# Re-timing of the context split, transposed-input copies and second feed-forward matmul, with layer-norm scratch moved from the hidden buffer to the gate buffers

A Trainium2 kernel in raw Bass, reviewed for correctness before it was run.

## The reference

~~~python
import numpy as np
import jax
import jax.numpy as jnp
def _softmax(x, axis=-1):
    return jax.nn.softmax(x, axis=axis)
def _gelu(x):
    return jax.nn.gelu(x, approximate=True)
def _silu(x):
    return jax.nn.silu(x)
def _sigmoid(x):
    return jax.nn.sigmoid(x)
def _layernorm(x, axis=-1, eps=1e-05):
    m = jnp.mean(x, axis=axis, keepdims=True)
    v = jnp.var(x, axis=axis, keepdims=True)
    return (x - m) / jnp.sqrt(v + eps)
def _scatter_add(tgt, idx, src, axis=0):
    return tgt.at[idx].add(src)
def _segment_sum(src, seg, n):
    return jax.ops.segment_sum(src, seg, n)
kernel_name = 'mk_xattn_ffn_d1_seqx_r4_8d5bec'
def setup_inputs(seed: int=0):
    np.random.seed(seed)
    _w = jnp.asarray
    def _rec_inputs():
        import jax
        import jax.numpy as jnp
        _rk = jax.random.key(seed)
        x = -0.000125 + 0.9999 * jax.random.normal(jax.random.fold_in(_rk, 1), (64, 128, 256), jnp.float32)
        _lenS = 128 - jax.random.randint(jax.random.fold_in(_rk, 7), (64,), 0, max(1, 128 // 4) + 1, jnp.int32)
        _lenS2 = 128 - jax.random.randint(jax.random.fold_in(_rk, 8), (64,), 0, max(1, 128 // 4) + 1, jnp.int32)
        _ctx_768P = jax.random.normal(jax.random.fold_in(_rk, 11), (64, 16, 192), jnp.float32)
        _ctx_768c = jax.random.dirichlet(jax.random.fold_in(_rk, 511), 0.3 * jnp.ones((16,), jnp.float32), (64, 128))
        _ctx_768t = jnp.einsum('bsk,bkd->bsd', _ctx_768c, _ctx_768P)
        _ctx_768t = _ctx_768t * jax.lax.rsqrt(jnp.mean(jnp.square(_ctx_768t)) + 1e-12) * 0.953939
        ctx_768 = 0.00243539 + 0.99952 * (_ctx_768t + 0.3 * jax.random.normal(jax.random.fold_in(_rk, 611), (64, 128, 192), jnp.float32))
        return (x, ctx_768)
    x, ctx_768 = _rec_inputs()
    def _L0_xattn_setup():
        import jax, jax.numpy as jnp
        import numpy as np
        HEADS = 16
        DIM_HEAD = 64
        RANK = 32
        LORA_W = 1.0
        IPA_SCALE = 1.0
        IPA_TOKENS = 4
        SCALE = DIM_HEAD ** (-0.5)
        def _split_heads(t):
            b, n, _ = t.shape
            return t.reshape(b, n, HEADS, DIM_HEAD).transpose(0, 2, 1, 3)
        def _merge_heads(t):
            b, h, n, d = t.shape
            return t.transpose(0, 2, 1, 3).reshape(b, n, h * d)
        def _attention(q_in, k_in, v_in):
            q = _split_heads(q_in)
            k = _split_heads(k_in)
            v = _split_heads(v_in)
            s = jnp.einsum('bhid,bhjd->bhij', q, k) * SCALE
            p = jax.nn.softmax(s, axis=-1)
            o = jnp.einsum('bhij,bhjd->bhid', p, v)
            return _merge_heads(o)
        def _lora(t, down, up, alpha):
            return t @ down @ up * (LORA_W * alpha[0] / RANK)
        key = jax.random.key(seed)
        ks = jax.random.split(key, 20)
        B, N, QD, CD, ID = (8, 1024, 256, 192, HEADS * DIM_HEAD)
        CTX = 77 + IPA_TOKENS
        s = 0.02
        return {'x': jax.random.normal(ks[0], (B, N, QD), jnp.float32), 'context': jax.random.normal(ks[1], (B, CTX, CD), jnp.float32), 'Wq': jax.random.normal(ks[2], (QD, ID), jnp.float32) * s, 'Wk': jax.random.normal(ks[3], (CD, ID), jnp.float32) * s, 'Wv': jax.random.normal(ks[4], (CD, ID), jnp.float32) * s, 'Wo': jax.random.normal(ks[5], (ID, QD), jnp.float32) * s, 'bo': jnp.zeros((QD,), jnp.float32), 'q_down': jax.random.normal(ks[6], (QD, RANK), jnp.float32) * s, 'q_up': jax.random.normal(ks[7], (RANK, ID), jnp.float32) * s, 'q_alpha': jnp.ones((1,), jnp.float32) * RANK, 'k_down': jax.random.normal(ks[8], (CD, RANK), jnp.float32) * s, 'k_up': jax.random.normal(ks[9], (RANK, ID), jnp.float32) * s, 'k_alpha': jnp.ones((1,), jnp.float32) * RANK, 'v_down': jax.random.normal(ks[10], (CD, RANK), jnp.float32) * s, 'v_up': jax.random.normal(ks[11], (RANK, ID), jnp.float32) * s, 'v_alpha': jnp.ones((1,), jnp.float32) * RANK, 'o_down': jax.random.normal(ks[12], (ID, RANK), jnp.float32) * s, 'o_up': jax.random.normal(ks[13], (RANK, QD), jnp.float32) * s, 'o_alpha': jnp.ones((1,), jnp.float32) * RANK, 'Wk_ipa': jax.random.normal(ks[14], (CD, ID), jnp.float32) * s, 'Wv_ipa': jax.random.normal(ks[15], (CD, ID), jnp.float32) * s}
    _L0_xattn_all = _L0_xattn_setup()
    _L0_xattn_in = {k: v for k, v in _L0_xattn_all.items() if k in ('Wq', 'Wk', 'Wv', 'Wo', 'bo', 'q_down', 'q_up', 'q_alpha', 'k_down', 'k_up', 'k_alpha', 'v_down', 'v_up', 'v_alpha', 'o_down', 'o_up', 'o_alpha', 'Wk_ipa', 'Wv_ipa')}
    del _L0_xattn_all
    def _L0_ffn_setup():
        import jax, jax.numpy as jnp
        import numpy as np
        B, S, D_MODEL, D_HIDDEN = (4, 512, 256, 1024)
        def act_quant(x):
            scale = 127.0 / jnp.clip(jnp.max(jnp.abs(x), axis=-1, keepdims=True), 1e-05)
            return jnp.clip(jnp.round(x * scale), -128, 127) / scale
        def weight_quant(w):
            scale = 1.0 / jnp.clip(jnp.mean(jnp.abs(w)), 1e-05)
            return jnp.clip(jnp.round(w * scale), -1, 1) / scale
        def bit_linear(x, w):
            xq = x + jax.lax.stop_gradient(act_quant(x) - x)
            wq = w + jax.lax.stop_gradient(weight_quant(w) - w)
            return jnp.einsum('bsd,hd->bsh', xq, wq)
        def depthwise_conv1d(x_bcl, w, b):
            y = jax.lax.conv_general_dilated(x_bcl, w, window_strides=(1,), padding=[(1, 1)], dimension_numbers=('NCH', 'OIH', 'NCH'), feature_group_count=x_bcl.shape[1])
            return y + b[None, :, None]
        key = jax.random.key(seed)
        ks = jax.random.split(key, 5)
        lim1 = 1.0 / np.sqrt(D_MODEL)
        lim2 = 1.0 / np.sqrt(D_HIDDEN)
        limc = 1.0 / np.sqrt(3.0)
        return {'x': jax.random.normal(ks[0], (B, S, D_MODEL), dtype=jnp.float32), 'w1': jax.random.uniform(ks[1], (D_HIDDEN, D_MODEL), jnp.float32, -lim1, lim1), 'conv_w': jax.random.uniform(ks[2], (D_HIDDEN, 1, 3), jnp.float32, -limc, limc), 'conv_b': jax.random.uniform(ks[3], (D_HIDDEN,), jnp.float32, -limc, limc), 'w2': jax.random.uniform(ks[4], (D_MODEL, D_HIDDEN), jnp.float32, -lim2, lim2)}
    _L0_ffn_all = _L0_ffn_setup()
    _L0_ffn_in = {k: v for k, v in _L0_ffn_all.items() if k in ('w1', 'conv_w', 'conv_b', 'w2')}
    del _L0_ffn_all
    return {'x': x, 'ctx_768': ctx_768, 'L0_xattn_Wq': _L0_xattn_in['Wq'], 'L0_xattn_Wk': _L0_xattn_in['Wk'], 'L0_xattn_Wv': _L0_xattn_in['Wv'], 'L0_xattn_Wo': _L0_xattn_in['Wo'], 'L0_xattn_bo': _L0_xattn_in['bo'], 'L0_xattn_q_down': _L0_xattn_in['q_down'], 'L0_xattn_q_up': _L0_xattn_in['q_up'], 'L0_xattn_q_alpha': _L0_xattn_in['q_alpha'], 'L0_xattn_k_down': _L0_xattn_in['k_down'], 'L0_xattn_k_up': _L0_xattn_in['k_up'], 'L0_xattn_k_alpha': _L0_xattn_in['k_alpha'], 'L0_xattn_v_down': _L0_xattn_in['v_down'], 'L0_xattn_v_up': _L0_xattn_in['v_up'], 'L0_xattn_v_alpha': _L0_xattn_in['v_alpha'], 'L0_xattn_o_down': _L0_xattn_in['o_down'], 'L0_xattn_o_up': _L0_xattn_in['o_up'], 'L0_xattn_o_alpha': _L0_xattn_in['o_alpha'], 'L0_xattn_Wk_ipa': _L0_xattn_in['Wk_ipa'], 'L0_xattn_Wv_ipa': _L0_xattn_in['Wv_ipa'], 'L0_ffn_w1': _L0_ffn_in['w1'], 'L0_ffn_conv_w': _L0_ffn_in['conv_w'], 'L0_ffn_conv_b': _L0_ffn_in['conv_b'], 'L0_ffn_w2': _L0_ffn_in['w2']}
def reference(x, ctx_768, L0_xattn_Wq, L0_xattn_Wk, L0_xattn_Wv, L0_xattn_Wo, L0_xattn_bo, L0_xattn_q_down, L0_xattn_q_up, L0_xattn_q_alpha, L0_xattn_k_down, L0_xattn_k_up, L0_xattn_k_alpha, L0_xattn_v_down, L0_xattn_v_up, L0_xattn_v_alpha, L0_xattn_o_down, L0_xattn_o_up, L0_xattn_o_alpha, L0_xattn_Wk_ipa, L0_xattn_Wv_ipa, L0_ffn_w1, L0_ffn_conv_w, L0_ffn_conv_b, L0_ffn_w2):
    import jax
    import jax.numpy as jnp
    def _L0_xattn_ref(x, context, Wq, Wk, Wv, Wo, bo, q_down, q_up, q_alpha, k_down, k_up, k_alpha, v_down, v_up, v_alpha, o_down, o_up, o_alpha, Wk_ipa, Wv_ipa):
        import jax, jax.numpy as jnp
        import numpy as np
        HEADS = 16
        DIM_HEAD = 64
        RANK = 32
        LORA_W = 1.0
        IPA_SCALE = 1.0
        IPA_TOKENS = 4
        SCALE = DIM_HEAD ** (-0.5)
        def _split_heads(t):
            b, n, _ = t.shape
            return t.reshape(b, n, HEADS, DIM_HEAD).transpose(0, 2, 1, 3)
        def _merge_heads(t):
            b, h, n, d = t.shape
            return t.transpose(0, 2, 1, 3).reshape(b, n, h * d)
        def _attention(q_in, k_in, v_in):
            q = _split_heads(q_in)
            k = _split_heads(k_in)
            v = _split_heads(v_in)
            s = jnp.einsum('bhid,bhjd->bhij', q, k) * SCALE
            p = jax.nn.softmax(s, axis=-1)
            o = jnp.einsum('bhij,bhjd->bhid', p, v)
            return _merge_heads(o)
        def _lora(t, down, up, alpha):
            return t @ down @ up * (LORA_W * alpha[0] / RANK)
        q_in = x @ Wq + _lora(x, q_down, q_up, q_alpha)
        end = context.shape[1] - IPA_TOKENS
        org_ctx = context[:, :end, :]
        ipa_ctx = context[:, end:, :]
        k_in = org_ctx @ Wk + _lora(org_ctx, k_down, k_up, k_alpha)
        v_in = org_ctx @ Wv + _lora(org_ctx, v_down, v_up, v_alpha)
        out = _attention(q_in, k_in, v_in)
        ipa_k = ipa_ctx @ Wk_ipa
        ipa_v = ipa_ctx @ Wv_ipa
        out_ipa = _attention(q_in, ipa_k, ipa_v)
        out = out + IPA_SCALE * out_ipa
        return out @ Wo + bo + _lora(out, o_down, o_up, o_alpha)
    def _L0_ffn_ref(x, w1, conv_w, conv_b, w2):
        import jax, jax.numpy as jnp
        import numpy as np
        B, S, D_MODEL, D_HIDDEN = (4, 512, 256, 1024)
        def act_quant(x):
            scale = 127.0 / jnp.clip(jnp.max(jnp.abs(x), axis=-1, keepdims=True), 1e-05)
            return jnp.clip(jnp.round(x * scale), -128, 127) / scale
        def weight_quant(w):
            scale = 1.0 / jnp.clip(jnp.mean(jnp.abs(w)), 1e-05)
            return jnp.clip(jnp.round(w * scale), -1, 1) / scale
        def bit_linear(x, w):
            xq = x + jax.lax.stop_gradient(act_quant(x) - x)
            wq = w + jax.lax.stop_gradient(weight_quant(w) - w)
            return jnp.einsum('bsd,hd->bsh', xq, wq)
        def depthwise_conv1d(x_bcl, w, b):
            y = jax.lax.conv_general_dilated(x_bcl, w, window_strides=(1,), padding=[(1, 1)], dimension_numbers=('NCH', 'OIH', 'NCH'), feature_group_count=x_bcl.shape[1])
            return y + b[None, :, None]
        h = bit_linear(x, w1)
        h = depthwise_conv1d(h.transpose(0, 2, 1), conv_w, conv_b)
        h = h.transpose(0, 2, 1)
        h = jax.nn.silu(h)
        return bit_linear(h, w2)
    x = x + _L0_xattn_ref(_layernorm(x, axis=-1), ctx_768, L0_xattn_Wq, L0_xattn_Wk, L0_xattn_Wv, L0_xattn_Wo, L0_xattn_bo, L0_xattn_q_down, L0_xattn_q_up, L0_xattn_q_alpha, L0_xattn_k_down, L0_xattn_k_up, L0_xattn_k_alpha, L0_xattn_v_down, L0_xattn_v_up, L0_xattn_v_alpha, L0_xattn_o_down, L0_xattn_o_up, L0_xattn_o_alpha, L0_xattn_Wk_ipa, L0_xattn_Wv_ipa)
    x = x + _L0_ffn_ref(_layernorm(x, axis=-1), L0_ffn_w1, L0_ffn_conv_w, L0_ffn_conv_b, L0_ffn_w2)
    return x
_drawn_inputs = setup_inputs
def setup_inputs(seed=0):
    import zlib
    import numpy as np
    out = dict(_drawn_inputs(seed))
    spreads = {'L0_xattn_bo': (0.0, 0.1)}
    factors = {'L0_xattn_Wq': 8.0,
     'L0_xattn_Wk': 8.0,
     'L0_xattn_q_down': 8.0,
     'L0_xattn_q_up': 8.0,
     'L0_xattn_k_down': 8.0,
     'L0_xattn_k_up': 8.0,
     'L0_xattn_v_down': 5.707,
     'L0_xattn_v_up': 5.564,
     'L0_xattn_o_down': 3.418,
     'L0_xattn_o_up': 3.394,
     'L0_xattn_Wk_ipa': 8.0}
    for name, (base, spread) in spreads.items():
        noise = np.random.default_rng([zlib.crc32(name.encode()), seed]).standard_normal(out[name].shape)
        drawn = base * np.exp(spread * noise) if base else spread * noise
        out[name] = jnp.asarray(drawn.astype(out[name].dtype))
    for name, factor in factors.items():
        out[name] = (out[name] * factor).astype(out[name].dtype)
    return out
~~~

## The kernel before

This version passed the check below.

Parts that the change does not touch are left out, as marked.

~~~python
from contextlib import ExitStack
import concourse.bass as bass
from concourse import mybir
F32 = mybir.dt.float32
F32R = mybir.dt.float32r
BF16 = mybir.dt.bfloat16
ALU = mybir.AluOpType
ACT = mybir.ActivationFunctionType
AX = mybir.AxisListType
P = 128
SEQS, TOK, DM = 64, 128, 256
CD = 192
CH = CD // 2
HEADS, DH = 16, 64
ID = HEADS * DH
RANK = 32
IPA = 4
ORG = TOK - IPA
HID = 1024
NB = 4
GROUPS = SEQS // NB
T = NB * TOK
PAIRS = HEADS // 2
QUADS = HEADS // 4
CHUNKS = QUADS * NB
HALVES = 2 * CHUNKS
CT = HID // P
LN_EPS = 1e-5
CLIP = 1e-5
MAGIC = 12582912.0
UNITS = 2 + 6 * QUADS
U_Q, U_K, U_V = (0, 3), (1, 4), (2, 5)
N_STATS, N_VAR, N_POW, N_NORM = 0, 3, 4, 6
N_XT = 8
N_CIN = 7
N_CSPLIT = 8
N_KI = 10
N_Q, N_K, N_V = (10, 14), (11, 15), (13, 16)
N_QUAD = (0, 8, 15, 23)
TERNARY = 5
TERNARY_SUM = TERNARY + 4
M_FIN = 2
M_SCALE = 1
EARLY_HALVES = N_XT + 2
M_X2 = (4, 7)
M_STATS = 7
M_POW, M_NORM = 9, 9
M_QT, M_BC1 = 13, 14
M_F1 = 15
M_TILE = (0, 1, 2, 4, 5, 6, 8, 9)
M_LAG = (1, 1, 2, 3, 3)
M_HOFF = 4
M_HMAX = M_F1 + M_TILE[-1] + M_HOFF
M_HT, M_BC2 = M_HMAX + 2, M_HMAX + 4
M_Q2 = M_HMAX + 5
M_F2 = (M_HMAX + 8, M_HMAX + 10)
M_COPY = M_Q2 + 2
Q2_DVE = CT - CT // 4
FINISH_HALVES = M_F2[1] + M_FIN + 1
class At:
    def __init__(self, off, reg=None, lo=None, hi=None):
        self.off, self.reg = off, reg
        self.lo, self.hi = (off, off) if reg is None else (lo, hi)
    def shift(self, k):
        return At(self.off + k, self.reg, self.lo + k, self.hi + k)
    def exists(self, first=0):
        return self.lo >= first and self.hi < GROUPS
    def count(self, per, k):
        return per * self.off + k if self.reg is None else self.reg * per + (per * self.off + k)
def chunk_at(g, s):
    return (g.shift(-1), s + CHUNKS) if s < 0 else (g, s)
def quad_at(n):
    return N_QUAD.index(n) if n in N_QUAD else None
def tile_at(n):
    return M_TILE.index(n) if n in M_TILE else -1
def need(eng, sem, value):
    if isinstance(value, int) and value <= 0:
        return
    eng.wait_ge(sem, value)
def run_groups(eng, steps):
    for g in (0, 1):
        for n in range(HALVES):
            steps(At(g), n)
    with eng.Fori(2, GROUPS - 1) as reg:
        for n in range(HALVES):
            steps(At(0, reg, 2, GROUPS - 2), n)
    for g in (GROUPS - 1, GROUPS, GROUPS + 1):
        for n in range(HALVES):
            steps(At(g), n)
def program(nc, x, ctxT, cipaT, Wq, Wk, Wv, Wo, bo, q_downT, q_up, k_downT, k_up, v_downT, v_up, o_downT, o_up,
            alphas, Wk_ipa, Wv_ipa, w1T, conv_w, conv_b, w2T, out):
    with ExitStack() as ctx:
        def sb(name, shape, dt=F32):
            return ctx.enter_context(nc.sbuf_tensor(name, shape, dt))
        def sem(name):
            return ctx.enter_context(nc.semaphore(name))
        WQ = [sb(f"WQ{i}", [P, 2, ID], F32R) for i in "hl"]
        WK = [sb(f"WK{i}", [P, ID], F32R) for i in "hl"]
        WKR = [sb(f"WKR{i}", [P, ID], F32R) for i in "hl"]
        WV = [sb(f"WV{i}", [P, ID], F32R) for i in "hl"]
        WVR = [sb(f"WVR{i}", [P, ID], F32R) for i in "hl"]
        WO = [sb(f"WO{i}", [P, PAIRS, DM], F32R) for i in "hl"]
        W1 = sb("W1", [P, 2, HID], BF16)
        W2 = sb("W2", [P, CT, DM], BF16)
        BO = sb("BO", [P, DM])
        CW = sb("CW", [P, CT, 3])
        CB = sb("CB", [P, CT])
        WD = sb("WD", [P, 2])
        IDF = sb("IDF", [P, P])
        IDB = sb("IDB", [P, P], BF16)
        ONES = sb("ONES", [P, 1])
        HALF = sb("HALF", [P, NB])
        XIN = sb("XIN", [P, NB, DM])
        CRAW = sb("CRAW", [P, T])
        RRAW = sb("RRAW", [P, T])
        KI = RRAW[:, 0:PAIRS * NB * IPA].rearrange("p (k n) -> p k n", k=PAIRS)
        XT = [sb(f"XT{i}", [P, 2, T], F32R) for i in "hl"]
        CTH = [sb(f"CT{i}", [P, T], F32R) for i in "hl"]
        CTR = sb("CTR", [P, T], F32R)
        QM = sb("QM", [P, PAIRS, 2, T])
        KT = sb("KT", [P, PAIRS, NB, TOK])
        V = sb("V", [P, NB, ID])
        SM = [sb(f"SM{i}", [P, 4, TOK]) for i in range(2)]
        PT = sb("PT", [P, 4, TOK])
        OT = [[sb(f"OT{i}{c}", [P, 2, TOK], F32R) for c in range(2)] for i in "hl"]
        OF = sb("OF", [P, 2, TOK])
        MX = [sb(f"MX{i}", [P, 8]) for i in range(2)]
        SU = [sb(f"SU{i}", [P, 8]) for i in range(2)]
        RC = [sb(f"RC{i}", [P, 8]) for i in range(2)]
        XRES = sb("XRES", [P, NB, DM])
        X2 = sb("X2", [P, NB, DM])
        Q1T = sb("Q1T", [P, 2, T], BF16)
        BC = sb("BC", [P, T])
        GBS = sb("GBS", [P, 4, NB, TOK])
        GB = [GBS[:, i] for i in range(4)]
        HP = sb("HP", [P, CT // 2, T, 2])
        BS = [sb(f"BS{i}", [P, NB, 6]) for i in range(2)]
        MV = [sb(f"MV{i}", [P, NB, 2]) for i in range(2)]
        VE = [sb(f"VE{i}", [P, NB]) for i in range(2)]
        RS = [sb(f"RS{i}", [P, NB]) for i in range(2)]
        AM = [sb(f"AM{i}", [P, NB]) for i in range(2)]
        AR = [sb(f"AR{i}", [P, NB]) for i in range(2)]
        AS = [sb(f"AS{i}", [P, NB]) for i in range(2)]
        AD = [sb(f"AD{i}", [P, NB]) for i in range(2)]
        SMALL = sb("SMALL", [P, 8])
        IDLE = sb("IDLE", [P, 2 + QUADS])
        HT = [HP[:, j // 2, :, j % 2] for j in range(CT)]
        h_flat = HP[:].rearrange("p k t i -> p (k t i)")
        h_rows = h_flat.rearrange("p (j t) -> p j t", j=CT)
        XN2 = h_rows[:, 6:8, :].rearrange("p a (b d) -> p (a b) d", d=DM)
        Q1 = h_rows[:, 5, :].bitcast(BF16).rearrange("p (b d) -> p b d", d=DM)
        Q2 = [h_rows[:, j, 0:T // 2].bitcast(BF16) for j in range(CT)]
        OUTT = h_rows[:, 0:NB, T // 2:T]
        HM = GB[1]
        PS = ctx.enter_context(nc.psum_tensor("PS", [P, 8, 512], F32))
        psS = PS[:, 0, :].rearrange("p (h k) -> p h k", h=4)
        psT = PS[:, 1, :].rearrange("p (h k) -> p h k", h=4)
        psO = PS[:, 2, 0:2 * TOK].rearrange("p (a k) -> p a k", a=2)
        psY = [PS[:, 3 + i, :].rearrange("p (b d) -> p b d", b=2) for i in range(2)]
        psU = [PS[:, 5 + i, :] for i in range(2)]
        psF = PS[:, 7, :]
        consts, ident = sem("consts"), sem("ident")
        small_in = [sem(f"small_in{i}") for i in range(3)]
        w_in = [sem(f"w_in{i}") for i in range(5)]
        du_full, du_used = sem("du_full"), sem("du_used")
        wsum, wsum_all, wscale = sem("wsum"), sem("wsum_all"), sem("wscale")
        w_high, w_low = sem("w_high"), sem("w_low")
        wq_steps = sem("wq_steps")
        kv_full, kv_used, ipa_out = sem("kv_full"), sem("kv_used"), sem("ipa_out")
        zeroed = sem("zeroed")
        x_in, c_in = sem("x_in"), sem("c_in")
        ln1_stats, ln1_mv, ln1_var, ln1_rstd, ln1_done = (sem(n) for n in ("ln1_stats", "ln1_mv", "ln1_var", "ln1_rstd", "ln1_done"))
        unit_full = sem("unit_full")
        unit_free = [sem(f"unit_free{i}") for i in range(2)]
        xt_high = sem("xt_high")
        c_high = sem("c_high")
        c_split = sem("c_split")
        ki_in = sem("ki_in")
        kipa_in = sem("kipa_in")
        vipa_in = [sem(f"vipa_in{q}") for q in range(QUADS)]
        s_full, max_done, sub_done, exp_done, sum_done, rec_done, p_done = (
            sem(n) for n in ("s_full", "max_done", "sub_done", "exp_done", "sum_done", "rec_done", "p_done"))
        s_used = sem("s_used")
        t_full, pt_done, o_full, ot_high, ot_done, y_done = (
            sem(n) for n in ("t_full", "pt_done", "o_full", "ot_high", "ot_done", "y_done"))
        xres_in, xres_done, x2_done = sem("xres_in"), sem("xres_done"), sem("x2_done")
        ln2_stats, ln2_mv, ln2_var, ln2_rstd, ln2_done = (sem(n) for n in ("ln2_stats", "ln2_mv", "ln2_var", "ln2_rstd", "ln2_done"))
        quant = [sem(f"quant{i}") for i in range(2)]
        q1_scaled, q1_done = sem("q1_scaled"), sem("q1_done")
        scale_done = sem("scale_done")
        q1t_full, q1t_done, bc_full, bc_done = (sem(n) for n in ("q1t_full", "q1t_done", "bc_full", "bc_done"))
        f1_full, g_done, t1_done, t2_done, t3_done, th_done, h_done = (
            sem(n) for n in ("f1_full", "g_done", "t1_done", "t2_done", "t3_done", "th_done", "h_done"))
# ... lines 194 to 199 left out
        vipa_dram = nc.dram_tensor("v_ipa_rows", [SEQS * IPA, ID], F32, kind="Internal").ap()
        kipa_dram = nc.dram_tensor("k_ipa_columns", [GROUPS, P, PAIRS * NB * IPA], F32, kind="Internal").ap()
# ... lines 202 to 208 left out
        q_dn_t, k_dn_t, v_dn_t, o_up_t = (x2_flat[:, 256 * i:256 * i + 256] for i in range(4))
        wo_raw = GBS[:].rearrange("p i b t -> p (i b t)").rearrange("p (k n) -> p k n", k=PAIRS)
        v_flat = V[:].rearrange("p b n -> p (b n)")
        wki_raw, wkir_raw, wvi_raw, wvir_raw = (v_flat[:, 1024 * i:1024 * i + 1024] for i in range(4))
# ... lines 213 to 225 left out
        DU_O = len(du)
        DU_N = DU_O + 4
# ... lines 228 to 234 left out
        def _(sp):
# ... lines 236 to 238 left out
            def project(g, n):
# ... lines 240 to 242 left out
                if n == N_CIN:
# ... lines 244 to 247 left out
                    sp.dma_start(RRAW[64:128, :], ctxT[i][P:CD, :]).then_inc(c_in, 16)
                if n == N_KI:
                    sp.wait_ge(c_split, g.count(1, 1))
                    i = g.off if g.reg is None else g.reg + g.off
                    sp.dma_start(RRAW[:, 0:PAIRS * NB * IPA], kipa_dram[i]).then_inc(ki_in, 16)
                q = quad_at(n - N_K[0])
                if q is not None:
# ... lines 255 to 257 left out
                    sp.dma_start(V[ORG:TOK, :, 256 * q:256 * q + 256],
                                 rows_of[i][:, :, 256 * q:256 * q + 256]).then_inc(vipa_in[q], 16)
            def attend(g, n):
                if n == 12 and g.exists():
                    need(sp, x2_done, g.count(2, 0))
                    sp.dma_start(XRES[:], seqs(x, g)).then_inc(xres_in, 16)
            def finish(g, n):
                if n == FINISH_HALVES - 1:
                    sp.wait_ge(fin_done, g.count(2, 2))
                    sp.dma_start(seqs(out, g), OUTT).then_inc(out_done, 16)
            for n in range(EARLY_HALVES):
                project(At(0), n)
            sp.dma_start(wq_raw, Wq.rearrange("(k p) n -> p k n", p=P)).then_inc(w_in[0], 16)
# ... lines 271 to 283 left out
            sp.dma_start(w2_raw.rearrange("p (k n) -> p k n", k=CT), w2T.rearrange("(k p) n -> p k n", p=P)).then_inc(w_in[3], 16)
            for n in range(EARLY_HALVES, HALVES):
                project(At(0), n)
            def steps(g, n):
                attend(g, n)
                if g.exists():
                    project(g, n + HALVES)
# ... lines 291 to 299 left out
        def _(pe):
# ... lines 301 to 304 left out
            def project(g, n):
                if n == N_XT:
                    pe.wait_ge(ln1_done, g.count(1, 1))
                    for k in range(2):
# ... lines 309 to 391 left out
            def finish(g, n):
                if n == M_QT:
# ... lines 394 to 396 left out
                    for k in range(2):
                        for b in range(NB):
                            m = pe.transpose(bank[:, k, b, :], Q1[:, b, P * k:P * k + P], IDB[:])
                    m.then_inc(q1t_full, 1)
                if n == M_BC1:
# ... lines 402 to 425 left out
                for c in range(2):
                    if n == M_F2[c]:
                        if c == 0:
                            pe.wait_ge(q2_done, g.count(CT, CT))
                        else:
                            pe.wait_ge(fin_done, g.count(2, 1))
                        for b in range(2):
                            tok = slice(TOK * (2 * c + b), TOK * (2 * c + b) + TOK)
                            for j in range(CT):
                                m = mm(psF[:, DM * b:DM * b + DM], Q2[j][:, tok], W2[:, j, :], start=(j == 0), stop=(j == CT - 1))
                        m.then_inc(f2_full, 1)
            pe.wait_ge(ident, 3)
            for n in range(EARLY_HALVES):
                project(At(0), n)
            def lora_product(i):
# ... lines 441 to 451 left out
                else:
                    for a in range(2):
                        k = 2 * (i - DU_O) + a
                        m = mm(bank[:, DM * a:DM * a + DM], o_dn_t[0:RANK, P * k:P * k + P], o_up_t[0:RANK, :], start=True, stop=True)
                    m.then_inc(du_full, 1)
            for i in range(DU_O):
# ... lines 458 to 462 left out
                bank = PS[:, i % 3, :]
                if i < PAIRS:
                    mm(bank[:, 0:256], wki_raw[0:CH, P * i:P * i + P], ci_t[0:CH, :], start=True, stop=False)
                    mm(bank[:, 0:256], wkir_raw[0:CH, P * i:P * i + P], cir_t[0:CH, :], start=False, stop=True).then_inc(kv_full, 1)
                else:
                    a, c = divmod(i - PAIRS, 2)
                    mm(bank, ci_t[0:CH, P * a:P * a + P], wvi_raw[0:CH, 512 * c:512 * c + 512], start=True, stop=False)
                    mm(bank, cir_t[0:CH, P * a:P * a + P], wvir_raw[0:CH, 512 * c:512 * c + 512], start=False, stop=True).then_inc(kv_full, 1)
            pe.wait_ge(kv_used, 12)
            for i in range(DU_O, DU_N):
                lora_product(i)
            pe.wait_ge(w_low, 6)
            for n in range(EARLY_HALVES, HALVES):
                project(At(0), n)
            pe.wait_ge(zeroed, 2)
            pe.wait_ge(w_low, len(splits))
            def ternary(g, n):
                if g.off == 0 and n == TERNARY_SUM:
                    pe.wait_ge(wsum, 2)
                    mm(psF[:, 0:2], ONES[:].broadcast_to([P, P]), SMALL[:, 4:6], start=True, stop=True).then_inc(wsum_all, 1)
                if g.off == 1 and n == 0:
                    pe.wait_ge(wscale, 4)
            def steps(g, n):
                if n % 2 == 0:
                    p_v(g, n // 2)
                    transpose_p(g, n // 2)
                    scores(g, n // 2)
                    project_out(g, n // 2)
                if g.reg is None:
                    ternary(g, n)
                if g.exists():
                    project(g, n + HALVES)
                if g.shift(1).exists(1):
                    project(g.shift(1), n)
                if g.shift(-2).exists():
                    finish(g.shift(-2), n + HALVES)
                if g.shift(-1).exists():
                    finish(g.shift(-1), n)
            run_groups(pe, steps)
        @block.scalar
        def _(act):
            def project(g, n):
                if n == N_CSPLIT:
                    act.wait_ge(c_in, g.count(48, 48))
                    need(act, unit_full, g.count(UNITS, 0))
                    act.activation(CTH[0][:], CRAW[:], ACT.Identity)
                    act.activation(CTR[:], RRAW[:], ACT.Identity).then_inc(c_high, 1)
                if n == N_XT:
                    for k in range(2):
                        act.wait_ge(unit_full, g.count(UNITS, k + 1))
                        act.activation(XT[0][:, k, :], psU[k], ACT.Identity).then_inc(xt_high, 1)
                for a in range(2):
                    q = quad_at(n - N_Q[a] - 1)
                    if q is not None:
                        u = 2 + 6 * q + U_Q[a]
                        act.wait_ge(unit_full, g.count(UNITS, u + 1))
                        act.activation(QM[0:64, 2 * q + a, 0, :], psU[u % 2][0:64, :], ACT.Identity)
                        act.activation(QM[64:128, 2 * q + a, 1, :], psU[u % 2][64:128, :], ACT.Identity).then_inc(unit_free[u % 2], 1)
                    q = quad_at(n - N_K[a] - 1)
                    if q is not None:
                        u = 2 + 6 * q + U_K[a]
                        act.wait_ge(unit_full, g.count(UNITS, u + 1))
                        act.activation(KT[:, 2 * q + a, :, 0:ORG], psU[u % 2].rearrange("p (b t) -> p b t", b=NB)[:, :, 0:ORG],
                                       ACT.Identity).then_inc(unit_free[u % 2], 1)
                q = quad_at(n - N_V[1] - 1)
                if q is not None:
                    u = 2 + 6 * q + U_V[1]
                    act.wait_ge(unit_full, g.count(UNITS, u + 1))
                    act.activation(V[0:ORG, 2:4, 256 * q:256 * q + 256],
                                   psU[u % 2][0:ORG, :].rearrange("p (b n) -> p b n", b=2), ACT.Identity).then_inc(unit_free[u % 2], 1)
            def transposed_copy(g, s):
                gc, c = chunk_at(g, s - 2)
                if gc.exists():
                    act.wait_ge(t_full, gc.count(CHUNKS, c + 1))
                    act.activation(PT[:], psT, ACT.Identity).then_inc(pt_done, 1)
            def output_copies(g, s):
                gc, c = chunk_at(g, s - 3)
                if gc.exists():
                    act.wait_ge(o_full, gc.count(CHUNKS, c + 1))
                    act.activation(OT[0][c % 2][:], psO, ACT.Identity)
                    need(act, ot_done, gc.count(CHUNKS, c))
                    act.activation(OF[:], psO, ACT.Identity).then_inc(ot_high, 1)
            def exponentials(g, s):
                if g.exists():
                    act.wait_ge(sub_done, g.count(CHUNKS, s + 1))
                    for h in range(4):
                        m = act.activation(SM[s % 2][:, h, 0:ORG], psS[:, h, 0:ORG], ACT.Exp, bias=MX[s % 2][:, h:h + 1],
                                           accum_out=SU[s % 2][:, h:h + 1])
                    m.then_inc(s_used, 1)
                    act.activation(SM[s % 2][:, :, ORG:TOK], SM[s % 2][:, :, ORG:TOK], ACT.Exp).then_inc(exp_done, 1)
# ... lines 553 to 585 left out
            for t, src in ((o_dn_t[0:RANK, :], o_downT), (o_up_t[0:RANK, :], o_up),
                           (BO[:], bo.broadcast_to([P, DM])), (CW[:], conv_w), (CB[:], conv_b)):
                act.dma_start(t, src).then_inc(small_in[2], 16)
            for n in range(EARLY_HALVES):
                project(At(0), n)
            def high_part(i):
# ... lines 592 to 607 left out
            act.wait_ge(du_used, DU_N)
            for n in range(EARLY_HALVES, HALVES):
                project(At(0), n)
            act.wait_ge(small_in[2], 5 * 16)
# ... lines 612 to 623 left out
                if n % 2 == 0:
                    exponentials(g, n // 2)
            run_groups(act, steps)
        @block.vector
        def _(dve):
            dve.memset(ONES[:], 1.0)
            dve.memset(HALF[:], -0.5).then_inc(consts, 1)
            def variance(g, i, stats_sem, mv_sem, var_sem):
                dve.wait_ge(stats_sem, g.count(1, 1))
                dve.memset(IDLE[:, i:i + 1], 0.0)
                for b in range(NB):
                    m = dve.bn_aggr(MV[i][:, b, :], BS[i][:, b, :])
                m.then_inc(mv_sem, 1)
                dve.wait_ge(mv_sem, g.count(1, 1))
                dve.tensor_scalar(VE[i][:], MV[i][:, :, 1], LN_EPS, None, ALU.add).then_inc(var_sem, 1)
            def normalise(i, dst, src):
                for b in range(NB):
                    m = dve.tensor_scalar(dst[:, b, :], src[:, b, :], MV[i][:, b, 0:1], RS[i][:, b:b + 1],
                                          ALU.subtract, ALU.mult)
                return m
            def scales(g, i, clip, levels, worth):
                step = lambda k: dve.wait_ge(quant[i], g.count(3, k))
                step(1)
                dve.tensor_scalar(AM[i][:], AR[i][:], clip, None, ALU.max).then_inc(quant[i], 1)
                step(2)
                dve.tensor_scalar(AD[i][:], AM[i][:], worth, WD[:, i:i + 1], ALU.mult, ALU.mult)
                dve.reciprocal(AR[i][:], AM[i][:]).then_inc(quant[i], 1)
                step(3)
                dve.tensor_scalar(AS[i][:], AR[i][:], levels, None, ALU.mult).then_inc(scale_done, 1)
            def project(g, n):
                if n in (N_STATS, N_STATS + 1):
                    if n == N_STATS:
                        dve.wait_ge(x_in, g.count(16, 16))
                    for b in range(2 * (n - N_STATS), 2 * (n - N_STATS) + 2):
                        m = dve.bn_stats(BS[0][:, b, :], XIN[:, b, :])
                    if n == N_STATS + 1:
                        m.then_inc(ln1_stats, 1)
                if n == N_VAR:
                    variance(g, 0, ln1_stats, ln1_mv, ln1_var)
                if n == N_NORM:
                    dve.wait_ge(ln1_rstd, g.count(1, 1))
                    normalise(0, XIN, XIN).then_inc(ln1_done, 1)
                if n == N_CSPLIT:
                    dve.wait_ge(c_high, g.count(1, 1))
                    dve.tensor_tensor(CTH[1][:], CRAW[:], CTH[0][:].bitcast(F32), ALU.subtract)
                    dve.tensor_tensor(CTR[64:128, :], RRAW[64:128, :], CTR[64:128, :].bitcast(F32), ALU.subtract).then_inc(c_split, 1)
                if n == N_XT + 1:
                    for k in range(2):
                        dve.wait_ge(xt_high, g.count(2, k + 1))
                        dve.tensor_tensor(XT[1][:, k, :], psU[k], XT[0][:, k, :].bitcast(F32), ALU.subtract).then_inc(unit_free[k], 1)
                q = quad_at(n - N_V[0] - 1)
                if q is not None:
                    u = 2 + 6 * q + U_V[0]
                    dve.wait_ge(unit_full, g.count(UNITS, u + 1))
                    dve.tensor_copy(V[0:ORG, 0:2, 256 * q:256 * q + 256],
                                    psU[u % 2][0:ORG, :].rearrange("p (b n) -> p b n", b=2)).then_inc(unit_free[u % 2], 1)
            def attend(g, s):
                gc, c = chunk_at(g, s - 1)
                if gc.exists():
                    dve.wait_ge(exp_done, gc.count(CHUNKS, c + 1))
                    dve.tensor_reduce(SU[c % 2][:, 4:8], SM[c % 2][:, :, ORG:TOK], AX.X, ALU.add).then_inc(sum_done, 1)
                    dve.wait_ge(sum_done, gc.count(CHUNKS, c + 1))
                    dve.reciprocal(RC[c % 2][:], SU[c % 2][:]).then_inc(rec_done, 1)
                if g.exists():
                    dve.wait_ge(s_full, g.count(CHUNKS, s + 1))
                    dve.tensor_reduce(MX[s % 2][:, 4:8], psS[:, :, ORG:TOK], AX.X, ALU.max, negate=True).then_inc(max_done, 1)
                    dve.tensor_reduce(MX[s % 2][:, 0:4], psS[:, :, 0:ORG], AX.X, ALU.max, negate=True)
                    dve.wait_ge(max_done, g.count(CHUNKS, s + 1))
                    dve.tensor_tensor(SM[s % 2][:, :, ORG:TOK], psS[:, :, ORG:TOK],
                                      MX[s % 2][:, 4:8].unsqueeze(2).broadcast_to([P, 4, IPA]), ALU.add).then_inc(sub_done, 1)
            def finish(g, n):
                for c in range(2):
                    if n == M_F2[c] + M_FIN:
                        dve.wait_ge(f2_full, g.count(2, c + 1))
                        if c == 0:
                            dve.wait_ge(copy_done, g.count(1, 1))
                        for b in range(2 * c, 2 * c + 2):
                            m = dve.scalar_tensor_tensor(out=OUTT[:, b, :], in0=psF[:, DM * (b % 2):DM * (b % 2) + DM],
                                                         scalar=AD[1][:, b:b + 1], in1=OUTT[:, b, :], op0=ALU.mult, op1=ALU.add)
                        m.then_inc(fin_done, 1)
                for c in range(2):
                    if n == M_X2[c]:
                        dve.wait_ge(y_done, g.count(CHUNKS, CHUNKS - 2 + 2 * c))
                        dve.wait_ge(xres_done, g.count(NB, 2 * c + 2))
                        if c == 0:
# ... lines 709 to 716 left out
                if n == M_NORM:
                    dve.wait_ge(ln2_rstd, g.count(1, 1))
                    normalise(1, XN2, X2).then_inc(ln2_done, 1)
                    dve.wait_ge(ln2_done, g.count(1, 1))
                    dve.tensor_reduce(AR[0][:], XN2, AX.X, ALU.max, apply_absolute_value=True).then_inc(quant[0], 1)
                if n == M_NORM + M_SCALE:
                    need(dve, h_done, g.count(CT, 0))
                    scales(g, 0, CLIP, 127.0, 1.0 / 127.0)
                    dve.wait_ge(scale_done, g.count(2, 1))
                    for b in range(NB):
                        m = dve.tensor_scalar(XN2[:, b, :], XN2[:, b, :], AS[0][:, b:b + 1], MAGIC, ALU.mult, ALU.add)
                    m.then_inc(q1_scaled, 1)
                    dve.wait_ge(q1_scaled, g.count(1, 1))
                    dve.tensor_scalar(Q1, XN2, MAGIC, None, ALU.subtract).then_inc(q1_done, 1)
                j = tile_at(n - M_F1 - M_LAG[2])
                if 0 <= j < CT:
# ... lines 733 to 751 left out
                if 0 <= j < CT:
                    dve.wait_ge(th_done, g.count(CT, j + 1))
                    y = HT[j].rearrange("p (b t) -> p b t", b=NB)
                    dve.scalar_tensor_tensor(out=y, in0=GB[j % 4], scalar=1.0, in1=y, op0=ALU.add, op1=ALU.mult).then_inc(h_done, 1)
                if n in (M_HMAX, M_HMAX + 1):
                    if n == M_HMAX:
                        dve.wait_ge(h_done, g.count(CT, CT))
                    for b in range(2 * (n - M_HMAX), 2 * (n - M_HMAX) + 2):
                        dve.tensor_reduce(HM[:, b, :], HP[:, :, TOK * b:TOK * b + TOK, :].rearrange("p k t i -> p t k i"), AX.XY, ALU.max,
                                          apply_absolute_value=True).then_inc(hm_done, 1)
# ... lines 762 to 771 left out
                for j in range(CT):
                    if n == M_Q2 + j // 4:
# ... lines 774 to 778 left out
                        dve.tensor_scalar(Q2[j], GB[j % 4].rearrange("p b t -> p (b t)"), MAGIC, MAGIC,
                                          ALU.add, ALU.subtract).then_inc(q2_done, 1)
            for n in range(EARLY_HALVES):
                project(At(0), n)
            dve.wait_ge(small_in[0], 3 * 16)
# ... lines 784 to 813 left out
            for i in range(6, len(splits)):
                low_part(i)
            for n in range(EARLY_HALVES, HALVES):
                project(At(0), n)
            raws = ((w1_raw, W1), (w2_raw, W2))
# ... lines 819 to 821 left out
            def ternary_scale():
                dve.wait_ge(wsum_all, 1)
                dve.tensor_scalar(WD[:], psF[:, 0:2], 1.0 / (HID * DM), CLIP, ALU.mult, ALU.max).then_inc(wscale, 1)
                dve.wait_ge(wscale, 1)
                dve.reciprocal(SMALL[:, 6:8], WD[:]).then_inc(wscale, 1)
# ... lines 827 to 847 left out
            def steps(g, n):
                if n % 2 == 0:
                    attend(g, n // 2)
                if g.reg is None and g.off == 0:
                    ternary(n)
# ... lines 853 to 862 left out
        def _(pool):
# ... lines 864 to 873 left out
            def project(g, n):
# ... lines 875 to 878 left out
                if q is not None:
# ... lines 880 to 884 left out
                    m.then_inc(kipa_in, 1)
            def attend(g, n):
                s, half = divmod(n, 2)
                gc, c = chunk_at(g, s - 1)
                if half == 0 and gc.exists():
                    pool.wait_ge(rec_done, gc.count(CHUNKS, c + 1))
                    for i, part in enumerate((SM[c % 2][:, :, 0:ORG], SM[c % 2][:, :, ORG:TOK])):
                        shape = [P, 4, (ORG, IPA)[i]]
                        m = pool.tensor_tensor(part, part, RC[c % 2][:, 4 * i:4 * i + 4].unsqueeze(2).broadcast_to(shape), ALU.mult)
                    m.then_inc(p_done, 1)
            def finish(g, n):
                if n == M_POW:
                    pool.wait_ge(ln2_var, g.count(1, 1))
                    pool.tensor_tensor(RS[1][:], VE[1][:], HALF[:], ALU.pow).then_inc(ln2_rstd, 1)
                for j in range(CT):
                    if n == M_Q2 + j // 4 and j % 4 == 3:
                        pool.wait_ge(bc_done, g.count(2, 2))
                        if j >= 4:
                            pool.wait_ge(q2_done, g.count(CT, j - 3))
                        pool.tensor_tensor(GB[j % 4].rearrange("p b t -> p (b t)"), HT[j], BC[:], ALU.mult).then_inc(q2_scaled[1], 1)
            for n in range(EARLY_HALVES):
                project(At(0), n)
            pool.wait_ge(w_low, 6)
            pool.wait_ge(du_used, DU_O)
            pool.memset(QM[0:64, :, 1, :], 0.0).then_inc(zeroed, 1)
            pool.wait_ge(zeroed, 1)
            pool.memset(QM[64:128, :, 0, :], 0.0).then_inc(zeroed, 1)
            pool.wait_ge(zeroed, 2)
            pool.wait_ge(du_used, DU_N)
            for n in range(EARLY_HALVES, HALVES):
                project(At(0), n)
            def attend_low(g, n):
                s, half = divmod(n, 2)
                gc, c = chunk_at(g, s - 3)
                if half == 1 and gc.exists():
                    pool.wait_ge(ot_high, gc.count(CHUNKS, c + 1))
                    pool.tensor_tensor(OT[1][c % 2][:], OF[:], OT[0][c % 2][:].bitcast(F32),
                                       ALU.subtract).then_inc(ot_done, 1)
            def residual(g, n):
                if n in (16, 18, 20, 22) and g.exists():
                    b = (n - 16) // 2
                    pool.wait_ge(xres_in, g.count(16, 16))
                    pool.tensor_tensor(XRES[:, b, :], XRES[:, b, :], BO[:], ALU.add).then_inc(xres_done, 1)
            def steps(g, n):
                if g.exists():
                    project(g, n + HALVES)
                if g.shift(-2).exists():
                    finish(g.shift(-2), n + HALVES)
                if g.shift(1).exists(1):
                    project(g.shift(1), n)
                if g.shift(-1).exists():
                    finish(g.shift(-1), n)
                residual(g, n)
                attend(g, n)
                attend_low(g, n)
            run_groups(pool, steps)
def kernel(**inputs):
    import numpy as np
    import concourse.bacc as bacc
    from concourse.bass_utils import run_bass_kernel_spmd
    a = {k: np.asarray(v) for k, v in inputs.items()}
    w = {k.removeprefix("L0_xattn_").removeprefix("L0_ffn_"): v for k, v in a.items()}
    ctx = w["ctx_768"]
    arrays = {
        "x": w["x"],
        "ctxT": ctx.reshape(GROUPS, NB, TOK, CD).transpose(0, 3, 1, 2).reshape(GROUPS, CD, T),
        "cipaT": ctx[:, ORG:, :].transpose(2, 0, 1).reshape(CD, SEQS * IPA),
        "Wq": w["Wq"], "Wk": w["Wk"], "Wv": w["Wv"], "Wo": w["Wo"], "bo": w["bo"].reshape(1, DM),
        "q_downT": w["q_down"].T, "q_up": w["q_up"], "k_downT": w["k_down"].T, "k_up": w["k_up"],
        "v_downT": w["v_down"].T, "v_up": w["v_up"], "o_downT": w["o_down"].T, "o_up": w["o_up"],
        "alphas": np.concatenate([w["q_alpha"], w["k_alpha"], w["v_alpha"], w["o_alpha"]]).reshape(1, 4),
        "Wk_ipa": w["Wk_ipa"], "Wv_ipa": w["Wv_ipa"],
        "w1T": w["w1"].T, "conv_w": w["conv_w"].reshape(CT, P, 3).transpose(1, 0, 2), "conv_b": w["conv_b"].reshape(CT, P).T, "w2T": w["w2"].T,
    }
    nc = bacc.Bacc("TRN2", target_bir_lowering=False, num_devices=1)
    feeds, args = {}, []
    for name, v in arrays.items():
        v = np.ascontiguousarray(v)
        feeds[f"in_{name}"] = v
        args.append(nc.dram_tensor(f"in_{name}", v.shape, mybir.dt.from_np(v.dtype), kind="ExternalInput").ap())
    args.append(nc.dram_tensor("out_y", (SEQS, TOK, DM), F32, kind="ExternalOutput").ap())
    program(nc, *args)
    r = run_bass_kernel_spmd(nc, [feeds], core_ids=[0])
    return r.results[0]["out_y"]
~~~

## The change

The change relieves the crowded halves around the start of a group. The context split is spread over two halves (ScalarE at 9, VectorE at 10), the ScalarE copies of the transposed input move to half 9, and the second feed-forward matmul moves one half later. `XN2` and `Q1` now live in the gate buffers `GBS`, so the next group's normalisation no longer shares `HP` with the previous group's quantised rows and output. GpSimd serves the attention chain first in each half. `EARLY_HALVES` and `N_KI` follow the new split times, so the whole split still runs before the weight preparation.

~~~diff
--- before.py
+++ after.py
@@ -32,17 +32,17 @@
 U_Q, U_K, U_V = (0, 3), (1, 4), (2, 5)
 N_STATS, N_VAR, N_POW, N_NORM = 0, 3, 4, 6
 N_XT = 8
 N_CIN = 7
-N_CSPLIT = 8
-N_KI = 10
+N_CSPLIT = (9, 10)
+N_KI = 11
 N_Q, N_K, N_V = (10, 14), (11, 15), (13, 16)
 N_QUAD = (0, 8, 15, 23)
 TERNARY = 5
 TERNARY_SUM = TERNARY + 4
 M_FIN = 2
 M_SCALE = 1
-EARLY_HALVES = N_XT + 2
+EARLY_HALVES = N_XT + 3
 M_X2 = (4, 7)
 M_STATS = 7
 M_POW, M_NORM = 9, 9
 M_QT, M_BC1 = 13, 14
@@ -52,9 +52,9 @@
 M_HOFF = 4
 M_HMAX = M_F1 + M_TILE[-1] + M_HOFF
 M_HT, M_BC2 = M_HMAX + 2, M_HMAX + 4
 M_Q2 = M_HMAX + 5
-M_F2 = (M_HMAX + 8, M_HMAX + 10)
+M_F2 = (M_HMAX + 9, M_HMAX + 11)
 M_COPY = M_Q2 + 2
 Q2_DVE = CT - CT // 4
 FINISH_HALVES = M_F2[1] + M_FIN + 1
 class At:
@@ -146,10 +146,11 @@
         IDLE = sb("IDLE", [P, 2 + QUADS])
         HT = [HP[:, j // 2, :, j % 2] for j in range(CT)]
         h_flat = HP[:].rearrange("p k t i -> p (k t i)")
         h_rows = h_flat.rearrange("p (j t) -> p j t", j=CT)
-        XN2 = h_rows[:, 6:8, :].rearrange("p a (b d) -> p (a b) d", d=DM)
-        Q1 = h_rows[:, 5, :].bitcast(BF16).rearrange("p (b d) -> p b d", d=DM)
+        gb_flat = GBS[:].rearrange("p i b t -> p (i b t)")
+        XN2 = gb_flat[:, 2 * T:4 * T].rearrange("p (b d) -> p b d", d=DM)
+        Q1 = gb_flat[:, T:2 * T].bitcast(BF16).rearrange("p (b d) -> p b d", d=DM)
         Q2 = [h_rows[:, j, 0:T // 2].bitcast(BF16) for j in range(CT)]
         OUTT = h_rows[:, 0:NB, T // 2:T]
         HM = GB[1]
         PS = ctx.enter_context(nc.psum_tensor("PS", [P, 8, 512], F32))
@@ -501,14 +502,14 @@
             run_groups(pe, steps)
         @block.scalar
         def _(act):
             def project(g, n):
-                if n == N_CSPLIT:
+                if n == N_CSPLIT[0]:
                     act.wait_ge(c_in, g.count(48, 48))
                     need(act, unit_full, g.count(UNITS, 0))
                     act.activation(CTH[0][:], CRAW[:], ACT.Identity)
                     act.activation(CTR[:], RRAW[:], ACT.Identity).then_inc(c_high, 1)
-                if n == N_XT:
+                if n == N_XT + 1:
                     for k in range(2):
                         act.wait_ge(unit_full, g.count(UNITS, k + 1))
                         act.activation(XT[0][:, k, :], psU[k], ACT.Identity).then_inc(xt_high, 1)
                 for a in range(2):
@@ -662,9 +663,9 @@
                     variance(g, 0, ln1_stats, ln1_mv, ln1_var)
                 if n == N_NORM:
                     dve.wait_ge(ln1_rstd, g.count(1, 1))
                     normalise(0, XIN, XIN).then_inc(ln1_done, 1)
-                if n == N_CSPLIT:
+                if n == N_CSPLIT[1]:
                     dve.wait_ge(c_high, g.count(1, 1))
                     dve.tensor_tensor(CTH[1][:], CRAW[:], CTH[0][:].bitcast(F32), ALU.subtract)
                     dve.tensor_tensor(CTR[64:128, :], RRAW[64:128, :], CTR[64:128, :].bitcast(F32), ALU.subtract).then_inc(c_split, 1)
                 if n == N_XT + 1:
@@ -925,8 +926,10 @@
                     b = (n - 16) // 2
                     pool.wait_ge(xres_in, g.count(16, 16))
                     pool.tensor_tensor(XRES[:, b, :], XRES[:, b, :], BO[:], ALU.add).then_inc(xres_done, 1)
             def steps(g, n):
+                attend(g, n)
+                attend_low(g, n)
                 if g.exists():
                     project(g, n + HALVES)
                 if g.shift(-2).exists():
                     finish(g.shift(-2), n + HALVES)
@@ -934,10 +937,8 @@
                     project(g.shift(1), n)
                 if g.shift(-1).exists():
                     finish(g.shift(-1), n)
                 residual(g, n)
-                attend(g, n)
-                attend_low(g, n)
             run_groups(pool, steps)
 def kernel(**inputs):
     import numpy as np
     import concourse.bacc as bacc
~~~

## The check

The check is the build for the chip, then a run in the instruction-level simulator with its race detector on. The run must end, and the outputs must be finite and agree with the reference within bounds. The ways it can end:

A. it passes
B. a data race: two accesses to the same memory (SBUF, PSUM or DRAM) that nothing orders, a PSUM bank conflict among them
C. a semaphore race: a wait that different increments can meet, or an increment or clear that is not ordered with a wait and can change what the wait sees
D. deadlock or hang: instructions wait on each other for ever, whether the build finds the cycle, the simulator stops, or the run times out
E. NaN or inf turns up in an output or on the way
F. wrong values: finite, but they differ from the reference by more than the check allows
G. a read of memory that was never written or still holds another tile's data, or an access out of bounds
H. the build refuses the kernel: no space, an operand or instruction that the hardware rules do not allow, or a check of the builder such as low-precision accumulation
I. the chip stops the program with an error

## The review, before the run

**GBS reuse.** `XN2` covers GB[2] and GB[3], and `Q1` covers GB[1]. The previous group's last use of these is the Q2 scaling at `M_Q2 + j // 4` = 33 and 34, which are halves 1 and 2 of the step. VectorE reads every GB there into `Q2[j]`, including GpSimd's GB[3]. VectorE writes `XN2` only from half 9 on and `Q1` at half 10, behind its own waits on `ln2_stats` and `ln2_mv`, which come after those reads. PE reads `Q1` at half 13. The conv tiles write GB again only behind the first matmul, which follows the PE transposes in PE order. `wo_raw` also sits in GBS, but it is consumed before the groups run. Safe. Sizes also fit: 1024 fp32 for `XN2`, and 512 fp32 viewed as 1024 bf16 for `Q1`.

**F2 shift.** `M_F2` becomes (37, 39), so PE works at halves 5 and 7, and VectorE finishes at 7 and 9. `FINISH_HALVES` becomes 42, so the store is issued at 41 and waits `fin_done`. PE's second F2 waits for the finish that VectorE issues in the same half, as before. Bank 7 is next needed at half 13, behind `q1_done` from half 10. Safe.

**GpSimd order.** `attend` waits `rec_done`, which VectorE issues first in its half. `attend_low` waits `ot_high`, which rests on PE and on an older `ot_done`. VectorE's wait on `ln2_rstd` at half 9 now sits behind one `attend_low`, and nothing visible closes a cycle.

**Context split in steady state.** ScalarE at 9 produces `c_high`, VectorE at 10 produces `c_split`, and SP refills `RRAW` at 11 behind `c_split`. Counts are unchanged. The previous group's last unit is at 16 + 23 = 39, which is half 7 of the next step. That is before ScalarE's `unit_full` wait at 9.

**Prologue: least trusted.** Every engine runs `for n in range(EARLY_HALVES): project(At(0), n)` before the weights exist. `EARLY_HALVES` was 8 + 2 = 10, so halves 0 to 9 ran early. It is now 8 + 3 = 11, so half 10 runs early too.

`N_Q = (10, 14)` and `N_QUAD[0] = 0` are unchanged. ScalarE evacuates a Q unit at `quad_at(n - N_Q[a] - 1)`, that is half 11, so PE must issue the first Q unit (u = 2, `psU[0]`) at half 10. The PE lines themselves are not shown, but the old limit equalled `N_Q[0]` exactly.

The PE guard for the split weights, `pe.wait_ge(w_low, 6)`, stands after the early loop, after `lora_product`, and before the loop that starts at `EARLY_HALVES`. In the new version PE therefore multiplies `XT` by `WQ` with only `ident`, `ln1_done` and the unit semaphores behind it. `XT` is ready (ScalarE and VectorE at half 9, both early), so PE does not block. `WQ` has not been written. It needs the Wq load, the LoRA product that PE issues later, and the high and low splits.

A deadlock is unlikely, because the early Q unit waits only on early work. A race report is also less likely. The writes of `WQ` should follow `du_full`, which PE raises after this matmul, so the early read is ordered before the write. It simply reads memory that was never filled.

The simulator holds NaN there. Unit 2 becomes NaN, ScalarE copies it into `QM` at half 11, and group 0's heads of pair 0 score NaN. Softmax and the output projection carry it into the first four sequences.

SP at 11 (`N_KI` and the first `vipa` load) and ScalarE at 11 stay outside the early loop. Only PE has work at the newly included half that needs prepared weights.

The alternatives are that a hidden line guards the Q unit, or that the tool names the fault as an unwritten read.

Numerics are otherwise unchanged.

A 0.15, B 0.08, C 0.01, D 0.05, E 0.46, F 0.04, G 0.20, H 0.005, I 0.005

Forecast: E

## The result

The version read memory that it had not written, or went out of bounds.

~~~text
RuntimeError: Attempt to read data for sbuf tensor WQh (id: 6) accessed memory that's uninitialized
~~~

## The repair

A later version passed the same check. Against the failing version:

~~~diff
--- before.py
+++ after.py
@@ -35,19 +35,19 @@
 N_CIN = 7
 N_CSPLIT = (9, 10)
 N_KI = 11
 N_Q, N_K, N_V = (10, 14), (11, 15), (13, 16)
 N_QUAD = (0, 8, 15, 23)
 TERNARY = 5
 TERNARY_SUM = TERNARY + 4
 M_FIN = 2
 M_SCALE = 1
-EARLY_HALVES = N_XT + 3
+EARLY_HALVES = N_XT + 2
 M_X2 = (4, 7)
 M_STATS = 7
 M_POW, M_NORM = 9, 9
 M_QT, M_BC1 = 13, 14
 M_F1 = 15
 M_TILE = (0, 1, 2, 4, 5, 6, 8, 9)
 M_LAG = (1, 1, 2, 3, 3)
 M_HOFF = 4
 M_HMAX = M_F1 + M_TILE[-1] + M_HOFF
~~~

## Why

**The fault.** The change sets `EARLY_HALVES = N_XT + 3`, which is 8 + 3 = 11, where it had been 8 + 2 = 10. Every engine uses that number as the limit of its prologue loop, `for n in range(EARLY_HALVES):` / `project(At(0), n)`, which runs before the weights are prepared. Halves 0 to 9 used to run early, and now half 10 does too.

`N_Q, N_K, N_V = (10, 14), (11, 15), (13, 16)` did not move. ScalarE drains a Q unit where `quad_at(n - N_Q[a] - 1)` is a quad. With `a = 0` and `N_QUAD[0] = 0`, that is half 11. The unit is u = 2 + 6·0 + 0 = 2. The matmul that fills it is in lines left out; `N_Q[0]`, with the drain one half after it, points to half 10. The old limit equalled `N_Q[0]`, so the early loop stopped just short of it.

**Order of events on PE.** The queue starts with `pe.wait_ge(ident, 3)`, then runs the early loop, then the LoRA products `lora_product(i)`, and only then reaches `pe.wait_ge(w_low, 6)` and the loop `for n in range(EARLY_HALVES, HALVES):`. In the failing version the first Q unit sits in the early loop, ahead of that wait. `XT` is ready at half 9 on ScalarE and VectorE, so nothing shown makes PE stall. It reads the weight tile `WQ[0]`, which the code names `WQh` through `f"WQ{i}"`. The simulator refuses the read: `Attempt to read data for sbuf tensor WQh (id: 6) accessed memory that's uninitialized`.

**The repair.** It is one line, `EARLY_HALVES = N_XT + 2`. The early loop ends at half 9 again. PE's half 10 moves into the second loop, behind `pe.wait_ge(w_low, 6)` and therefore behind the first six of the weight splits that `w_low` counts. This cures the fault, because the consumer now waits for its weights. It does not merely quiet the check. The later version passed with everything else in the change kept: the new `M_F2`, the gate-buffer scratch, the GpSimd order and the two-half context split.

One side effect is that group 0's context split is now itself divided by the prologue limit. ScalarE's part, `N_CSPLIT[0] = 9`, stays early. VectorE's part, `N_CSPLIT[1] = 10`, runs after its `low_part` weight splits. The K units that follow start at `N_K[0] = 11`, in the same later loop, and the later version passed the check with this order.

**Not settled.** The message does not name the instruction. The tie to the first Q unit rests on the `N_Q` arithmetic and on the repair. Whether `WQh` was wholly unwritten or only partly written at that moment is not shown.

## On a chip

It would do harm on a chip: the matmul would multiply group 0's input by whatever bytes lay in `WQh`, and ScalarE would copy the product into `QM` for pair 0. The two heads of that pair would then be wrong in the first four sequences, unless those bytes happened to be the prepared weights, and nothing in the code shown would signal it. This rests on the code; nothing shown says what unwritten SBUF holds on a chip.

## The review in hindsight

The review named the cause but chose the wrong letter. Its prologue section counted `EARLY_HALVES` from 10 to 11 against an unmoved `N_Q[0] = 10` and put the Q matmul ahead of `pe.wait_ge(w_low, 6)`, which is the fault, at the tile the tool names.

The step that went wrong is "Unit 2 becomes NaN, ScalarE copies it into `QM` at half 11". It assumed that the matmul would run and that the failure would first show as a NaN further on. The run stopped at the read of `WQh`, so the chain through `QM`, softmax and output was never reached. The review's own sentence "It simply reads memory that was never filled" already described case G, and it gave G 0.20 against 0.46 for E.

The other clearances, of `GBS`, `M_F2` and the GpSimd order, agree with the later version, which kept all three and passed.

## What to carry to other kernels

When a loop limit splits a schedule into a part before some setup and a part after it, list every engine's work at the index that crosses over and check each operand against the setup it needs. Here one constant moved half 10 ahead of the weights for PE, though it was raised for the context split. When an instruction reads a tile that nothing has yet written, the simulator can stop at that read, as it did for `WQh`, before any NaN travels to an output.
